# A change to a kernel

A Trainium2 kernel in raw Bass. Each change is traced through the code before it is run; then its result is given, and at the end why.

## The inputs

From the reference program:

~~~python
kernel_name = 'mk_adaln_ffn_d2_seqx_r4_a27a66'
~~~

The reference program's inputs, by name, type and shape:

~~~text
x: float32 [32, 64, 1024]
cond_128: float32 [32, 128]
fside_S_0: float32 [64]
L0_cond_weight: float32 [64, 16, 9]
L0_cond_c_weight: float32 [64, 128]
L0_ffn_w_up_codes: int32 [2818048]
L0_ffn_w_up_absmax: float32 [44032]
L0_ffn_b_up: float32 [2752]
L0_ffn_w_up_lora_a: float32 [1024, 16]
L0_ffn_w_up_lora_b: float32 [16, 2752]
L0_ffn_w_down_codes: int32 [2818048]
L0_ffn_w_down_absmax: float32 [44032]
L0_ffn_b_down: float32 [1024]
L0_ffn_w_down_lora_a: float32 [2752, 16]
L0_ffn_w_down_lora_b: float32 [16, 1024]
L1_cond_W0: float32 [128, 128]
L1_cond_b0: float32 [128]
L1_cond_W1: float32 [128, 128]
L1_cond_b1: float32 [128]
L1_cond_W2: float32 [128, 8]
L1_cond_b2: float32 [8]
L1_cond_weight: float32 [8, 64, 64, 1]
L1_cond_bias_k: float32 [8, 64]
L1_ffn_gate_w: float32 [8, 1024]
L1_ffn_gate_b: float32 [8]
L1_ffn_expert_w: float32 [8, 1024, 1024]
L1_ffn_expert_b: float32 [8, 1024]
~~~

## The kernel

This version passes the check below. Parts that the changes do not touch are left out, as marked.

~~~python
from contextlib import ExitStack
import concourse.bass as bass
import numpy as np
from concourse import mybir
F32 = mybir.dt.float32
F32R = mybir.dt.float32r
I32 = mybir.dt.int32
U32 = mybir.dt.uint32
ALU = mybir.AluOpType
ACT = mybir.ActivationFunctionType
AX = mybir.AxisListType
P = 128
B, CH, L = 32, 64, 1024
GROUPS, TAPS = 4, 9
GC = CH // GROUPS
J = P // GC
MB = L // J + 1
N = B * CH
HID = 2752
NT = -(-HID // P)
UNITS = NT // 2
CHUNK = 512
NC = N // CHUNK
CB = CHUNK // CH
JOBS = NC * UNITS
WT = 4 * UNITS
KT = L // P
R = 16
RS = 32
RK = 3 * RS
# ... lines 31 to 37 stand in the diff
SC = NS * ST // P
WIN = 4
# ... lines 40 to 58 left out
def wait(eng, sem, value):
    if isinstance(value, int) and value <= 0:
        return
    eng.wait_ge(sem, value)
# ... lines 63 to 68 left out
def program(nc, x_nat, x_conv, toep, cond_t, ctx_w_t, chan_bias, codes_up, codes_dn, am_up, am_dn, bias_up,
# ... lines 70 to 73 left out
    ctx = ExitStack()
    with ctx:
        def sem(name):
# ... lines 77 to 83 stand in the diff
        ident = sb(ctx, "ident", [P, P])
        ones = sb(ctx, "ones", [P, P])
        att_t = sb(ctx, "att_t", [E, B])
        logits = sb(ctx, "logits", [P, TILES, E])
        aggb = sb(ctx, "aggb", [P, TILES])
        gbs = sb(ctx, "gbs", [P, 1])
        pick = sb(ctx, "pick", [P, E])
# ... lines 91 to 133 stand in the diff
        z32 = sb(dyn, "z32", [P, 2, L])
        sb(dyn, "hidden_rest", [P, 2 * L])
        gts = sb(dyn, "gts", [P, KT, GQ])
        zt = sb(dyn, "zt", [P, L])
        bdg = sb(dyn, "bdg", [P, 2, P])
# ... lines 139 to 143 left out
        lora = sb(late, "lora", [RK, L], F32R)
        lora_t = sb(late, "lora_t", [RK, 2, P], F32R)
        lora_raw = sb(late, "lora_raw", [RK, P])
# ... lines 147 to 154 stand in the diff
        zth = sb(moe, "zth", [P, 2, KT, ST], F32R)
        ztl = sb(moe, "ztl", [P, 2, KT, ST], F32R)
        wraw = sb(moe, "wraw", [P, KT, L])
# ... lines 158 to 165 left out
        before = sb(moe, "before", [P, E, E])
# ... lines 167 to 187 left out
        xidx = sb(moe, "xidx", [P, 4], I32)
        moe.close()
# ... lines 190 to 202 stand in the diff
        lora_in, lora_split, lora_high_ready, lora_ready = (sem(n) for n in (
            "lora_in", "lora_split", "lora_high_ready", "lora_ready"))
        am_in = sem("am_in")
        head_ready, term_ready, term_added, scaled, ab_mm, w_ready, wh_ready, wl_ready = (sem(n) for n in (
            "head_ready", "term_ready", "term_added", "scaled", "ab_mm", "w_ready", "wh_ready", "wl_ready"))
        x1_in = [sem(f"x1_in{i}") for i in range(KT)]
        x1_used = sem("x1_used")
        up_mm, relu_done, hh_ready, hl_ready = sem("up_mm"), sem("relu_done"), sem("hh_ready"), sem("hl_ready")
        dn_mm, acc_added = sem("dn_mm"), sem("acc_added")
        bdg_in = [sem(f"bdg_in{i}") for i in range(2)]
# ... lines 213 to 226 left out
        xb_ready, y_ready = sem("xb_ready"), sem("y_ready")
        out_done = [sem(f"out_done{i}") for i in range(2)]
        act_passed, pool_passed, dve_passed = sem("act_passed"), sem("pool_passed"), sem("dve_passed")
        def whole(n):
            return wf[:, n // 4 % 2, n % 4]
        def high_part(n):
            return wh[:, 1 - n // 4 % 2, n % 4]
        def low_part(n):
            return wl[:, n // 4 % 2, n % 4]
        block = ctx.enter_context(nc.Block())
# ... lines 237 to 253 stand in the diff
                sp.dma_start(codes[:, n % 2], src[bass.ds(i * 4 + 2 * (n // 4) + n % 2, 1)].rearrange(
                    "a p n -> p (a n)")).then_inc(codes_in[n % 2], 16)
            def load_lora(i, n):
                wait(sp, lora_ready, i * 8 + n)
                src = lora_up_b if n % 4 < 2 else lora_dn_at
                sp.dma_start(lora_raw[:], src[bass.ds(i * 4 + 2 * (n // 4) + n % 2, 1)].rearrange(
                    "a r n -> (a r) n")).then_inc(lora_in, 16)
            def load_scales(i, n):
                t = i * 4 + 2 * (n // 4) + n % 2
                wait(sp, scaled, i * 8 + n)
                if n % 4 < 2:
                    sp.dma_start(am[:, 0:P].rearrange("p (o n) -> p o n", o=1), am_up[bass.ds(t, 1)].rearrange(
                        "a k (o n) -> (a k) o n", o=1).broadcast_to([16, 8, P])).then_inc(am_in, 16)
                else:
# ... lines 268 to 276 stand in the diff
                    else:
                        sp.wait_ge(up_mm, i * 8 + q)
                    sp.dma_start(ring[:, kt].rearrange("p s t -> p (s t)").bitcast(F32),
# ... lines 280 to 303 stand in the diff
                    if not isinstance(i, int) or i == 0 or k < 7:
                        load_codes(i, k + 5)
# ... lines 306 to 325 stand in the diff
                    wait(sp, wlr_ready, i * 16 + (8 * par + kt - 7))
                    sp.dma_start(wraw[:, kt], exp_w[bass.ds(e, 1), :, kt].rearrange("a p n -> p (a n)")).then_inc(wraw_in[kt], 16)
                wait(sp, xb_ready, i * 2 + (par - 1))
                sp.dma_start(ebs[:, par], exp_b[bass.ds(e, 1)].broadcast_to([P, L])).then_inc(eb_in[par], 16)
            sp.wait_ge(tiles_ready, 1)
# ... lines 331 to 335 left out
        def _(pool):
            last_row = pool.to_reg(N - 1)
            nc.gpsimd.memset(ident[:], 0.0).then_inc(ident_ready, 1)
            nc.gpsimd.memset(ones[:], 1.0).then_inc(ones_ready, 1)
# ... lines 340 to 367 stand in the diff
                    pool.dma_start(z_dram[bass.ds(i * 2 * P + k * P, P)], z32[:, k]).then_inc(z_stored[k], 16)
            pool.wait_ge(acc_added, TILES * UNITS)
# ... lines 370 to 407 left out
            def tile(i, s):
                left = NS if not isinstance(i, int) else NS - 2 * i - s
                if left > 3:
                    gather_z(i, s + 3)
                scatter(i, s)
                if left > 2:
                    gather_x(i, s + 2)
# ... lines 415 to 422 left out
            tile(NS // 2, 0)
            pool.wait_ge(out_done[0], 32 * (NS // 2 + 1))
# ... lines 425 to 443 stand in the diff
                    wait(act, dn_mm, i * 32 + 4 * (4 * unit + 4))
                look(whole(n), n, 0).then_inc(head_ready, 1)
            def ramps(i, n, terms):
                for m in terms:
                    e = NCH * n + m - 1
                    wait(act, term_added, i * (8 * NCH) + e - 1)
                    look(term[:, e % 2], n, m).then_inc(term_ready, 1)
            def lora_high(i, n):
                act.wait_ge(lora_in, i * 128 + 16 * (n + 1))
                wait(act, ab_mm, i * 8 + n - 1)
                nc.scalar.activation(lora_t[:, n % 2], lora_raw[:], ACT.Copy).then_inc(lora_high_ready, 1)
            def high(i, n):
                act.wait_ge(w_ready, i * 8 + n + 1)
                nc.scalar.activation(high_part(n), whole(n), ACT.Copy).then_inc(wh_ready, 1)
            def relu(i, q):
                act.wait_ge(up_mm, i * 8 + q + 1)
                act.sem_inc(act_passed, 1)
                for s in range(2):
                    nc.scalar.activation(bank[s], bank[s], ACT.Relu,
                                         bias=bup[:, bass.ds(i * 4 + 2 * (q // 4) + s, 1)]).then_inc(relu_done, 1)
                wait(act, dn_mm, i * 32 + 4 * (q - 1))
                act.wait_ge(relu_done, i * 16 + 2 * (q + 1))
# ... lines 466 to 518 stand in the diff
                relu(UNITS // 2, k + 1)
            act.wait_ge(aggb_ready, 2)
            def z_bias(i, p):
                act.wait_ge(z_mm, i * 2 + p + 1)
                wait(act, z_stored[p % 2], i * 16 + 16 * (p // 2))
                wait(act, z_tr, i * 2 + p - 1)
# ... lines 525 to 550 left out
                expert(i, 0, (i, 1))
                expert(i, 1, (i + 1, 0))
# ... lines 553 to 589 stand in the diff
                    dve.wait_ge(term_ready, i * (8 * NCH) + e + 1)
                    if m == 1:
# ... lines 592 to 605 left out
            def add_lora(i, n):
                dve.wait_ge(ab_mm, i * 8 + n + 1)
                dve.wait_ge(scaled, i * 8 + n + 1)
                nc.vector.tensor_tensor(whole(n), whole(n), pair[1][:], ALU.add).then_inc(w_ready, 1)
            def lora_low(i, n):
                dve.wait_ge(lora_high_ready, i * 8 + n + 1)
                nc.vector.tensor_tensor(lora_t[2 * RS:RK, n % 2], lora_raw[2 * RS:RK], lora_t[2 * RS:RK, n % 2],
                                        ALU.subtract).then_inc(lora_ready, 1)
            def low(i, n):
                dve.wait_ge(wh_ready, i * 8 + n + 1)
                nc.vector.tensor_tensor(low_part(n), whole(n), high_part(n), ALU.subtract).then_inc(wl_ready, 1)
            def hidden_low(i, q):
                dve.wait_ge(hh_ready, i * 8 + q + 1)
                h = 2 * (q % 2)
                nc.vector.tensor_tensor(hl[:, h:h + 2], pair[0][:].rearrange("p (s t) -> p s t", s=2), hh[:, h:h + 2],
                                        ALU.subtract).then_inc(hl_ready, 1)
            def add_down(i, q, j):
                dve.wait_ge(dn_mm, i * 32 + 4 * q + j + 1)
                if isinstance(i, int) and i == 0 and q < NC:
                    dve.wait_ge(acc_in[q], 16 * CT)
                else:
# ... lines 627 to 697 stand in the diff
                    scale(i, k + 4)
                    add_down(i, k, 2)
# ... lines 700 to 822 left out
        def _(pe):
            mm = nc.tensor.matmul
            def three(ps, ah, al, bh, bl, first, last):
                mm(ps, ah, bh, start=first, stop=False)
                mm(ps, ah, bl, start=False, stop=False)
# ... lines 828 to 864 stand in the diff
                wait(pe, w_ready, i * 8 + n)
                for h in range(2):
                    if n % 4 < 2:
                        for c in range(4):
                            ins = mm(bank[2 + h][:, c * P:(c + 1) * P], lora[:, (4 * h + c) * P:(4 * h + c + 1) * P],
                                     lora_t[:, n % 2], start=True, stop=True)
                    else:
                        ins = mm(bank[2 + h], lora_t[:, n % 2], lora[:, h * 512:(h + 1) * 512], start=True, stop=True)
                ins.then_inc(ab_mm, 1)
            def up(i, q, between=None):
# ... lines 875 to 889 stand in the diff
                    if kt == 3 and between:
                        lora_product(*between)
                return ins
            def down(i, q, between=None):
# ... lines 894 to 896 left out
                for j in range(CT):
                    wait(pe, acc_added, i * 32 + 4 * q + j - 1)
                    c = slice(j * P, (j + 1) * P)
                    for dh in range(2):
                        d = slice(dh * 512, (dh + 1) * 512)
                        for s in range(2):
                            n = 4 * (q // 4) + 2 + s
                            ins = three(bank[4 + 2 * (j % 2) + dh], hh[:, 2 * hp + s, c], hl[:, 2 * hp + s, c],
                                        high_part(n)[:, d], low_part(n)[:, d], s == 0, s == 1)
# ... lines 906 to 936 stand in the diff
                    ins = mm(bank[4 * (p % 2) + h], bdg[:, p % 2], rows, start=True, stop=True)
                ins.then_inc(z_mm, 1)
            def z_transposed(i, p):
                pe.wait_ge(z_ready, i * 2 + p + 1)
                wait(pe, zt_ready, i * 2 + p)
# ... lines 942 to 1007 left out
def layouts(x, cond_128, fside_S_0, L0_cond_weight, L0_cond_c_weight, L0_ffn_w_up_codes, L0_ffn_w_up_absmax,
# ... lines 1009 to 1017 left out
    x_conv = xp.reshape(B, GROUPS, GC, MB, J).transpose(2, 4, 0, 1, 3).reshape(P, B, GROUPS, MB)
    w = L0_cond_weight.reshape(GROUPS, GC, GC, TAPS)
    toep = np.zeros((GC, J, 2, GROUPS, J, GC), w.dtype)
# ... lines 1021 to 1030 left out
    kern = L1_cond_weight[..., 0]
    bias_up = padded(L0_ffn_b_up, 0, NT * P)
    bias_up[HID] = 1.0
    cd.reshape(NT * P, L)[HID] = len(NF4) - 1
    ad.reshape(2 * NT, L)[HID // 64] = L0_ffn_b_down
    lora_a = padded(L0_ffn_w_down_lora_a, 0, NT * P).reshape(NT, P, R).transpose(0, 2, 1)
# ... lines 1037 to 1050 stand in the diff
def kernel(**inputs):
    import concourse.bacc as bacc
# ... lines 1053 to 1061 left out
~~~

## The check

Each version is built for the chip and then run in the instruction-level simulator with its race detector on. The run must end, and the outputs must be finite and agree with the reference within bounds. A version can fail by a data race, a semaphore race, a deadlock, NaN or inf, wrong values, a read of memory that it has not written, or a refusal by the build. The simulator fills memory that was never written with NaN and refuses most reads of bytes that still belong to an earlier tile. The race detector takes semaphore waits and drains, with what follows from them, as order. Queue order serves between TensorE's matmuls and transposes, except in the row-tile case below; on another engine it does not order a compute instruction's write after an earlier compute instruction's read, whatever the distance. It also counts as data races, when nothing orders them, two engines on one PSUM bank and 32-partition quadrant, reads included; two matmuls from different row tiles of one tiling mode into one bank and quadrant; and two Pool instructions in which different Q7 cores both read or both write the same 16 partitions, the cores being counted from each operand's start partition. A wait on an engine's compute instruction covers its earlier compute instructions. Most reads of SBUF or PSUM bytes last written under another tensor's name are refused, padding included.

## Change 1, to the kernel above

~~~diff
--- before.py
+++ after.py
@@ -31,7 +31,7 @@
 E = 8
 TILES = N // P
 CT = TILES // NC
-CONV_ORDER = (1, 2, 3, 0)
+HB = B // 2
 GQ = 32
 ST = 256
 NS = (N + E * (ST - 1)) // ST
@@ -77,7 +77,7 @@
             return ctx.enter_context(nc.semaphore(name))
         def sb(stack, name, shape, dt=F32):
             return stack.enter_context(nc.sbuf_tensor(name, shape, dt))
-        bd_dram = nc.dram_tensor("pair_kernels", (TILES, P, P), F32, kind="Internal").ap()
+        bd_dram = nc.dram_tensor("batch_kernels", (B, CH, CH), F32, kind="Internal").ap()
         x1_dram = nc.dram_tensor("x1_parts", (NC, KT, P, 2 * CHUNK), F32, kind="Internal").ap()
         z_dram = nc.dram_tensor("z_rows", (N, L), F32, kind="Internal").ap()
         x_dram = nc.dram_tensor("x_rows", (N, L), F32, kind="Internal").ap()
@@ -91,43 +91,46 @@
         late = ExitStack()
         conv = ExitStack()
         stage1 = sb(conv, "stage1", [P, KT, 2, CHUNK], F32R)
-        kerns = sb(conv, "kerns", [E, CH, P])
+        with ExitStack() as early:
+            kerns = sb(early, "kerns", [E, CH * CH])
+            aggs = sb(early, "aggs", [B, CH * CH])
+        stage2 = sb(conv, "stage2", [P, KT, 2, CHUNK], F32R)
         conv.close()
         acc = sb(late, "acc", [P, TILES, L])
-        cprod = sb(conv, "cprod", [P, B, CH])
         cwt = sb(conv, "cwt", [P, CH])
         cbias = sb(conv, "cbias", [1, CH])
         kernb = sb(conv, "kernb", [E, P])
-        ct = sb(conv, "ct", [P, B])
+        ct = sb(conv, "ct", [P, P])
         w0s = sb(conv, "w0s", [P, P])
         w1s = sb(conv, "w1s", [P, P])
         w2s = sb(conv, "w2s", [P, E])
         b0s = sb(conv, "b0s", [P, 1])
         b1s = sb(conv, "b1s", [P, 1])
         b2s = sb(conv, "b2s", [1, E])
-        lora_f = sb(conv, "lora_f", [RK, L])
         hid1 = sb(conv, "hid1", [P, B])
         hid2 = sb(conv, "hid2", [P, B])
         satt = sb(conv, "satt", [B, 3 * E])
+        mask = sb(conv, "mask", [P, B])
+        ctxp = sb(conv, "ctxp", [P, CH], F32R)
+        lora_f = sb(conv, "lora_f", [RK, L])
+        tz0 = sb(conv, "tz0", [P, 2, GROUPS, P])
+        ctxd0 = sb(conv, "ctxd0", [P, HB, CH], F32R)
+        early_xcv = [sb(conv, f"early_xcv{i}", [P, 2, GROUPS, MB]) for i in range(1, 4)]
         conv.close()
         ring = sb(late, "ring", [P, KT, 2, CHUNK], F32R)
         low = ExitStack()
         wl = sb(low, "wl", [P, 2, 4, L], F32R)
         low.close()
-        sb(conv, "even_up", [P, 2, L])
-        xcv1 = sb(conv, "xcv1", [P, 2, GROUPS, MB])
+        sb(conv, "even_whole", [P, 4, L])
+        stage0 = sb(conv, "stage0", [P, KT, 2, CHUNK], F32R)
         conv.close()
-        sb(conv, "even_whole", [P, 4, L])
-        stage2 = sb(conv, "stage2", [P, KT, 2, CHUNK], F32R)
-        sb(conv, "even_up_high", [P, 2, L])
-        bds = sb(conv, "bds", [P, TILES, P])
+        sb(conv, "even_whole_too", [P, 4, L])
+        tz1 = sb(conv, "tz1", [P, 2, GROUPS, P])
+        ctxd1 = sb(conv, "ctxd1", [P, HB, CH], F32R)
+        late_xcv = [sb(conv, f"late_xcv{i}", [P, 2, GROUPS, MB]) for i in range(1, 4)]
         conv.close()
         wf = sb(late, "wf", [P, 2, 4, L])
         wh = sb(late, "wh", [P, 2, 4, L], F32R)
-        tz = sb(conv, "tz", [P, 2, GROUPS, P])
-        ctxb = sb(conv, "ctxb", [P, N])
-        x32 = sb(conv, "x32", [P, 2, KT, CH])
-        conv.close()
         hh = sb(late, "hh", [P, 4, CHUNK], F32R)
         hl = sb(late, "hl", [P, 4, CHUNK], F32R)
         dyn = ExitStack()
@@ -147,8 +150,9 @@
         bup = sb(late, "bup", [P, NT])
         xcv0 = sb(late, "xcv0", [P, 2, GROUPS, MB])
         late.close()
-        xcv = (xcv0, xcv1)
-        stages = (ring, stage1, stage2, stage1)
+        xcv = ((xcv0, *early_xcv), (xcv0, *late_xcv))
+        tz, ctxd = (tz0, tz1), (ctxd0, ctxd1)
+        stages = (stage0, stage1, stage2, ring)
         moe = ExitStack()
         whr = sb(moe, "whr", [P, 4, L], F32R)
         wlr = sb(moe, "wlr", [P, 4, L], F32R)
@@ -190,13 +194,14 @@
         pair = [ctx.enter_context(nc.psum_tensor(f"pair{i}", [P, 1024], F32)) for i in range(4)]
         bank = [pair[i // 2][:, i % 2 * 512:(i % 2 + 1) * 512] for i in range(8)]
         ident_ready, ones_ready = sem("ident_ready"), sem("ones_ready")
-        mlp_const, conv_const, ffn_const = sem("mlp_const"), sem("conv_const"), sem("ffn_const")
+        mlp_const, ffn_const = sem("mlp_const"), sem("ffn_const")
         mlp_mm, mlp_act, mlp_dve, att_ready = sem("mlp_mm"), sem("mlp_act"), sem("mlp_dve"), sem("att_ready")
-        agg_mm, agg_ready, bds_zero, bds_stored = sem("agg_mm"), sem("agg_ready"), sem("bds_zero"), sem("bds_stored")
+        agg_mm, agg_ready, aggs_stored, bdg_zero = sem("agg_mm"), sem("agg_ready"), sem("aggs_stored"), sem("bdg_zero")
         aggb_mm, aggb_ready = sem("aggb_mm"), sem("aggb_ready")
-        cprod_ready, ctx_mm, ctxb_ready = sem("cprod_ready"), sem("ctx_mm"), sem("ctxb_ready")
-        xcv_in = [sem(f"xcv_in{i}") for i in range(2)]
-        conv_mm, x32_ready, x1h_ready, x1l_ready = sem("conv_mm"), sem("x32_ready"), sem("x1h_ready"), sem("x1l_ready")
+        ctx_const, ctx_mm, ctx_split, mask_ready, ctxd_ready, tz_in = (sem(n) for n in (
+            "ctx_const", "ctx_mm", "ctx_split", "mask_ready", "ctxd_ready", "tz_in"))
+        xcv_in = [sem(f"xcv_in{i}") for i in range(4)]
+        conv_mm, x1h_ready, x1l_ready = sem("conv_mm"), sem("x1h_ready"), sem("x1l_ready")
         x1_stored = [sem(f"x1_stored{i}") for i in range(NC)]
         acc_in = [sem(f"acc_in{i}") for i in range(NC)]
         codes_in = [sem(f"codes_in{i}") for i in range(2)]
@@ -237,17 +242,12 @@
         MLP_CONSTS = 11
         @block.sync
         def _(sp):
-            for dst, src in ((ct[:], cond_t), (w0s[:], w0), (b0s[:], b0), (w1s[:], w1), (b1s[:], b1), (w2s[:], w2),
-                             (b2s[:], b2), (kerns[:], kern), (kernb[:], kern_b), (pick[:], gate_pick), (gbs[:], gate_b)):
-                sp.dma_start(dst, src).then_inc(mlp_const, 16)
-            for dst, src in ((cwt[:], ctx_w_t), (cbias[:], chan_bias), (tz[:], toep)):
-                sp.dma_start(dst, src).then_inc(conv_const, 16)
-            for dst, src in ((lora_f[:], lora_tab), (bup[:], bias_up)):
-                sp.dma_start(dst, src).then_inc(ffn_const, 16)
+            for dst, src in ((ct[:], cond_t), (cwt[:], ctx_w_t), (cbias[:], chan_bias)):
+                sp.dma_start(dst, src).then_inc(ctx_const, 16)
+            sp.dma_start(tz0[:], toep).then_inc(tz_in, 16)
             def load_pair(p):
-                wait(sp, conv_mm, 2 * p - 2)
-                b = CB * CONV_ORDER[2 * p // CB] + 2 * p % CB
-                sp.dma_start(xcv[p % 2][:], x_conv[:, b:b + 2]).then_inc(xcv_in[p % 2], 16)
+                wait(sp, conv_mm, 2 * p - 6)
+                sp.dma_start(xcv[p // 8][p % 4][:], x_conv[:, 2 * p:2 * p + 2]).then_inc(xcv_in[p % 4], 16)
             def load_codes(i, n):
                 wait(sp, term_ready, i * (8 * NCH) + NCH * (n - 1))
                 src = codes_up if n % 4 < 2 else codes_dn
@@ -268,9 +268,9 @@
                     sp.dma_start(am[:], am_dn[bass.ds(t, 1)].rearrange("a k (o n) -> (a k) o n", o=1)
                                  .broadcast_to([2, 64, L])).then_inc(am_in, 16)
             def load_x1(i, q):
-                if isinstance(i, int) and i == 0 and q < NC:
-                    sp.wait_ge(x1_stored[q], 16 * KT)
-                    sp.wait_ge(x1_stored[0], 16 * KT)
+                if isinstance(i, int) and i == 0 and q < 2 * NC:
+                    sp.wait_ge(x1_stored[q % NC], 16 * KT)
+                    sp.wait_ge(x1_stored[NC - 1], 16 * KT)
                 for kt in range(KT):
                     if kt < KT - 1:
                         sp.wait_ge(x1_used, i * (8 * (KT - 1)) + (KT - 1) * (q - 1) + kt + 1)
@@ -280,24 +280,30 @@
                                  x1_dram[q % NC, kt]).then_inc(x1_in[kt], 16)
             load_pair(0)
             load_codes(0, 0)
+            load_pair(1)
             load_lora(0, 0)
-            load_pair(1)
             load_codes(0, 1)
             load_scales(0, 0)
-            for p in range(2, B // 2):
+            for p in range(2, 7):
                 load_pair(p)
-                if p == 5:
-                    load_lora(0, 1)
-                if p == 10:
-                    load_scales(0, 1)
-                    load_codes(0, 2)
-                    load_lora(0, 2)
+            load_lora(0, 1)
+            load_scales(0, 1)
+            load_codes(0, 2)
+            load_pair(7)
+            load_pair(8)
+            load_lora(0, 2)
+            load_codes(0, 3)
             load_scales(0, 2)
-            load_codes(0, 3)
+            sp.wait_ge(up_mm, 1)
+            sp.wait_ge(x1_stored[0], 16 * KT)
+            sp.dma_start(tz1[:], toep).then_inc(tz_in, 16)
+            for p in range(9, 12):
+                load_pair(p)
             load_lora(0, 3)
-            load_x1(0, 1)
+            load_codes(0, 4)
             load_scales(0, 3)
-            load_codes(0, 4)
+            for p in range(12, B // 2):
+                load_pair(p)
             load_lora(0, 4)
             for i in rounds(sp, UNITS // 2, last=True):
                 for k in range(8):
@@ -306,20 +312,21 @@
                     load_scales(i, k + 4)
                     if not isinstance(i, int) or i == 0 or k < 7:
                         load_lora(i, k + 5)
-                    load_x1(i, k + 2)
+                    if not isinstance(i, int) or i > 0 or k + 2 >= NC:
+                        load_x1(i, k + 2)
             load_x1(UNITS // 2, 2)
             load_x1(UNITS // 2, 3)
             for t in range(TILES):
                 sp.wait_ge(acc_added, TILES * (UNITS - 1) + t + 1)
                 sp.dma_start(x_dram[t * P:(t + 1) * P], acc[:, t]).then_inc(x_stored[t % 2], 16)
-            sp.wait_ge(scaled, WT)
-            sp.wait_ge(ab_mm, WT)
+            sp.wait_ge(bdg_zero, 1)
             sp.dma_start(gts[:], gate_t).then_inc(gts_in, 16)
             for i in rounds(sp, TILES // 2):
                 for k in range(2):
                     wait(sp, z_mm, i * 2 + k - 1)
-                    sp.dma_start(bdg[:, k], bd_dram[bass.ds(i * 2 + k, 1)].rearrange(
-                        "a p n -> p (a n)")).then_inc(bdg_in[k], 16)
+                    for c in range(2):
+                        sp.dma_start(bdg[c * CH:(c + 1) * CH, k, c * CH:(c + 1) * CH], bd_dram[bass.ds(
+                            i * 4 + 2 * k + c, 1)].rearrange("a p n -> p (a n)")).then_inc(bdg_in[k], 16)
             def load_expert(i, par):
                 e = sp.value_load(eti[0:1, bass.ds(i * 2 + par, 1)], min_val=0, max_val=E - 1)
                 for kt in range(KT):
@@ -340,28 +347,31 @@
             pool.wait_ge(ident_ready, 1)
             nc.gpsimd.affine_select(out=ident[:], in_=ident[:], compare_op=ALU.not_equal, fill=1.0, base=0,
                                     pattern=[[-1, P]], channel_multiplier=1).then_inc(ident_ready, 1)
-            nc.gpsimd.memset(bds[:], 0.0).then_inc(bds_zero, 1)
             def store_x1(c):
-                pool.wait_ge(x1l_ready, CB * (CONV_ORDER.index(c) + 1))
+                pool.wait_ge(x1l_ready, CB * (c + 1))
                 for kt in range(KT):
                     pool.dma_start(x1_dram[c, kt], stages[c][:, kt].rearrange("p s t -> p (s t)").bitcast(F32)
                                    ).then_inc(x1_stored[c], 16)
             def load_rows(c):
                 for t in range(CT * c, CT * (c + 1)):
                     pool.dma_start(acc[:, t], x_nat[t * P:(t + 1) * P]).then_inc(acc_in[c], 16)
+            store_x1(0)
             store_x1(1)
+            pool.wait_ge(agg_ready, 8)
+            pool.dma_start(bd_dram.rearrange("b i o -> b (i o)"), aggs[:]).then_inc(aggs_stored, 16)
             store_x1(2)
-            pool.wait_ge(agg_ready, 8)
-            pool.dma_start(bd_dram.rearrange("q p n -> p q n"), bds[:]).then_inc(bds_stored, 16)
-            store_x1(3)
-            store_x1(0)
-            pool.wait_ge(x1_stored[3], 16 * KT)
+            pool.wait_ge(up_mm, 2)
             pool.wait_ge(x1_stored[1], 16 * KT)
             load_rows(0)
             load_rows(1)
-            pool.wait_ge(agg_mm, 4)
+            store_x1(3)
+            pool.wait_ge(up_mm, 3)
+            pool.wait_ge(x1_stored[2], 16 * KT)
             load_rows(2)
             load_rows(3)
+            pool.wait_ge(scaled, WT)
+            pool.wait_ge(ab_mm, WT)
+            nc.gpsimd.memset(bdg[:], 0.0).then_inc(bdg_zero, 1)
             for i in rounds(pool, TILES // 2):
                 for k in range(2):
                     wait(pool, z_ready, i * 2 + k + 1)
@@ -425,19 +435,35 @@
             pool.wait_ge(out_done[1], 32 * (NS // 2))
         @block.scalar
         def _(act):
-            act.wait_ge(mlp_mm, 1)
-            nc.scalar.activation(hid1[:], bank[4][:, 0:B], ACT.Gelu, bias=b0s[:, 0:1]).then_inc(mlp_act, 1)
-            act.wait_ge(mlp_mm, 2)
-            nc.scalar.activation(hid2[:], bank[5][:, 0:B], ACT.Gelu, bias=b1s[:, 0:1]).then_inc(mlp_act, 1)
-            act.wait_ge(mlp_dve, 2)
-            nc.scalar.activation(satt[:, 0:E], bank[6][0:B, 0:E], ACT.Exp, bias=satt[:, 2 * E:2 * E + 1],
-                                 accum_out=satt[:, 2 * E + 1:2 * E + 2]).then_inc(mlp_act, 1)
+            for dst, src in ((lora_f[:], lora_tab), (bup[:], bias_up)):
+                act.dma_start(dst, src).then_inc(ffn_const, 16)
+            for dst, src in ((w0s[:], w0), (b0s[:], b0), (w1s[:], w1), (b1s[:], b1), (w2s[:], w2), (b2s[:], b2),
+                             (kerns[:], kern), (kernb[:], kern_b), (pick[:], gate_pick), (gbs[:], gate_b)):
+                act.dma_start(dst, src).then_inc(mlp_const, 16)
+            act.wait_ge(ctx_mm, 1)
+            nc.scalar.activation(ctxp[:], bank[3][:, 0:CH], ACT.Copy).then_inc(ctx_split, 1)
+            def perceptron(step):
+                if step == 0:
+                    act.wait_ge(mlp_mm, 1)
+                    nc.scalar.activation(hid1[:], bank[0][:, 0:B], ACT.Gelu, bias=b0s[:, 0:1]).then_inc(mlp_act, 1)
+                elif step == 1:
+                    act.wait_ge(mlp_mm, 2)
+                    nc.scalar.activation(hid2[:], bank[1][:, 0:B], ACT.Gelu, bias=b1s[:, 0:1]).then_inc(mlp_act, 1)
+                else:
+                    act.wait_ge(mlp_dve, 2)
+                    nc.scalar.activation(satt[:, 0:E], bank[2][0:B, 0:E], ACT.Exp, bias=satt[:, 2 * E:2 * E + 1],
+                                         accum_out=satt[:, 2 * E + 1:2 * E + 2]).then_inc(mlp_act, 1)
+            def aggregated(j):
+                act.wait_ge(agg_mm, j + 1)
+                nc.scalar.activation(aggs[:, j * 512:(j + 1) * 512], bank[j % 2][0:B], ACT.Copy).then_inc(agg_ready, 1)
             def look(out, n, m):
                 sign, scale, bend = TERMS[m]
                 return nc.scalar.activation(out, codes[:, n % 2], ACT.Relu, scale=scale, bias=-scale * bend)
             def head(i, n):
                 act.wait_ge(codes_in[n % 2], i * 64 + 16 * (n // 2 + 1))
                 unit = n // 4 - 2
+                if isinstance(i, int) and i == 0 and n == 4:
+                    act.wait_ge(conv_mm, B)
                 if n % 4 < 2:
                     wait(act, up_mm, i * 8 + 4 * unit + 4)
                 else:
@@ -466,53 +492,63 @@
                 h = 2 * (q % 2)
                 nc.scalar.activation(hh[:, h:h + 2], pair[0][:].rearrange("p (s t) -> p s t", s=2), ACT.Copy).then_inc(hh_ready, 1)
             def conv_high(k):
-                c, col = CONV_ORDER[k // CB], k % CB * CH
-                act.wait_ge(x32_ready, k + 1)
-                nc.scalar.activation(stages[c][:, :, 0, col:col + CH], x32[:, k % 2], ACT.Copy).then_inc(x1h_ready, 1)
+                c, col = k // CB, k % CB * CH
+                act.wait_ge(conv_mm, k + 1)
+                nc.scalar.activation(stages[c][:, :, 0, col:col + CH], bank[4 + k % 4].rearrange("p (j o) -> p j o", j=J),
+                                     ACT.Copy).then_inc(x1h_ready, 1)
             act.wait_ge(ffn_const, 32)
-            nc.scalar.activation(lora[:], lora_f[:], ACT.Copy).then_inc(lora_split, 1)
-            lora_high(0, 0)
-            for g in range(8):
-                if g == 3:
+            for k in range(HB):
+                conv_high(k)
+                if k < 3:
+                    perceptron(k)
+                if k == 0:
+                    head(0, 0)
+                    ramps(0, 0, (1,))
+                elif k < 7:
+                    ramps(0, 0, (k + 1,))
+                elif k == 7:
+                    head(0, 1)
+                elif k < 15:
+                    ramps(0, 1, (k - 7,))
+                if k == 3:
+                    nc.scalar.activation(lora[:], lora_f[:], ACT.Copy).then_inc(lora_split, 1)
+                    lora_high(0, 0)
+                if k == 9:
                     lora_high(0, 1)
-                if g == 6:
-                    lora_high(0, 2)
-                if CONV_ORDER[g // 2] == 3:
-                    act.wait_ge(x1_stored[1], 16 * KT)
-                n = g // 4
-                for k in range(4):
-                    conv_high(4 * g + k)
-                    if k == 1:
-                        if g % 4 == 0:
-                            head(0, n)
-                        else:
-                            ramps(0, n, (3 * (g % 4),) if g % 4 < 3 else ())
-                if g % 4 == 0:
-                    ramps(0, n, (1, 2))
-                elif g % 4 == 1:
-                    ramps(0, n, (4, 5))
-                elif g % 4 == 2:
-                    ramps(0, n, (7,))
-                else:
-                    high(0, n)
-            act.wait_ge(conv_mm, B)
-            act.wait_ge(bds_stored, 16)
-            lora_high(0, 3)
+                if k == 10:
+                    high(0, 0)
+                if k >= 8:
+                    aggregated(k - 8)
             head(0, 2)
-            ramps(0, 2, range(1, 7))
+            lora_high(0, 2)
+            ramps(0, 2, (1,))
+            high(0, 1)
+            ramps(0, 2, range(2, 8))
             relu(0, 0)
-            ramps(0, 2, (7,))
-            head(0, 3)
-            ramps(0, 3, (1,))
-            high(0, 2)
-            ramps(0, 3, range(2, 8))
+            act.wait_ge(aggs_stored, 16)
+            for k in range(HB, HB + CB):
+                conv_high(k)
+                if k == HB:
+                    head(0, 3)
+                    lora_high(0, 3)
+                if k < HB + 7:
+                    ramps(0, 3, (k - HB + 1,))
+                if k == HB + 1:
+                    high(0, 2)
+            high(0, 3)
+            relu(0, 1)
+            for k in range(HB + CB, B):
+                conv_high(k)
             for i in rounds(act, UNITS // 2):
                 for k in range(8):
-                    high(i, k + 3)
+                    early = isinstance(i, int) and k == 0
+                    if not early:
+                        high(i, k + 3)
                     lora_high(i, k + 4)
                     head(i, k + 4)
                     ramps(i, k + 4, range(1, 7))
-                    relu(i, k + 1)
+                    if not early:
+                        relu(i, k + 1)
                     ramps(i, k + 4, (7,))
             high(UNITS // 2, 3)
             for k in range(3):
@@ -553,37 +589,39 @@
             expert(NS // 2, 0, None)
         @block.vector
         def _(dve):
-            dve.wait_ge(mlp_mm, 3)
-            nc.vector.reduce_max(satt[:, 2 * E + 2:2 * E + 3], bank[6][0:B, 0:E], AX.X).then_inc(mlp_dve, 1)
-            dve.wait_ge(mlp_dve, 1)
-            nc.vector.tensor_scalar(satt[:, 2 * E:2 * E + 1], satt[:, 2 * E + 2:2 * E + 3], -1.0, None,
-                                    ALU.mult).then_inc(mlp_dve, 1)
-            dve.wait_ge(mlp_act, 3)
-            nc.vector.reciprocal(satt[:, 2 * E + 3:2 * E + 4], satt[:, 2 * E + 1:2 * E + 2]).then_inc(mlp_dve, 1)
-            dve.wait_ge(mlp_dve, 3)
-            nc.vector.tensor_scalar(satt[:, E:2 * E], satt[:, 0:E], satt[:, 2 * E + 3:2 * E + 4], None,
-                                    ALU.mult).then_inc(mlp_dve, 1)
-            dve.wait_ge(mlp_mm, 4)
-            nc.vector.tensor_copy(att_t[:], bank[7][0:E, 0:B]).then_inc(att_ready, 1)
-            dve.wait_ge(conv_const, 48)
-            cb = ct[:].rearrange("p (b o) -> p b o", o=1).broadcast_to([P, B, CH])
-            cw = cwt[:].rearrange("p (b o) -> p b o", b=1).broadcast_to([P, B, CH])
-            nc.vector.tensor_tensor(cprod[:], cb, cw, ALU.mult).then_inc(cprod_ready, 1)
-            for h in range(NC):
-                dve.wait_ge(ctx_mm, h + 1)
-                nc.vector.tensor_copy(ctxb[:, h * 512:(h + 1) * 512], bank[h]).then_inc(ctxb_ready, 1)
-            dve.wait_ge(ctxb_ready, NC)
-            dve.wait_ge(aggb_mm, 1)
-            for c in range(2):
-                rows = slice(64 * c, 64 * c + 64)
-                nc.vector.tensor_copy(aggb[rows, :], bank[6][rows, 0:B].rearrange("p (q c) -> p q c", c=2)[:, :, c]).then_inc(aggb_ready, 1)
-            def pair_kernels(i):
-                dve.wait_ge(agg_mm, i + 1)
-                dve.wait_ge(bds_zero, 1)
-                for c in range(2):
-                    rows = slice(64 * c, 64 * c + 64)
-                    src = bank[6 + i % 2][rows, :].rearrange("p (o q c) -> p q o c", q=TILES, c=2)[:, :, :, c]
-                    nc.vector.tensor_copy(bds[rows, :, 64 * c + 16 * i:64 * c + 16 * i + 16], src).then_inc(agg_ready, 1)
+            def perceptron(step):
+                if step == 0:
+                    dve.wait_ge(mlp_mm, 3)
+                    nc.vector.reduce_max(satt[:, 2 * E + 2:2 * E + 3], bank[2][0:B, 0:E], AX.X).then_inc(mlp_dve, 1)
+                    dve.wait_ge(mlp_dve, 1)
+                    nc.vector.tensor_scalar(satt[:, 2 * E:2 * E + 1], satt[:, 2 * E + 2:2 * E + 3], -1.0, None,
+                                            ALU.mult).then_inc(mlp_dve, 1)
+                elif step == 1:
+                    dve.wait_ge(mlp_act, 3)
+                    nc.vector.reciprocal(satt[:, 2 * E + 3:2 * E + 4], satt[:, 2 * E + 1:2 * E + 2]).then_inc(mlp_dve, 1)
+                    dve.wait_ge(mlp_dve, 3)
+                    nc.vector.tensor_scalar(satt[:, E:2 * E], satt[:, 0:E], satt[:, 2 * E + 3:2 * E + 4], None,
+                                            ALU.mult).then_inc(mlp_dve, 1)
+                elif step == 2:
+                    dve.wait_ge(mlp_mm, 4)
+                    nc.vector.tensor_copy(att_t[:], bank[0][0:E, 0:B]).then_inc(att_ready, 1)
+                else:
+                    dve.wait_ge(aggb_mm, 1)
+                    for c in range(2):
+                        rows = slice(64 * c, 64 * c + 64)
+                        nc.vector.tensor_copy(aggb[rows, :], bank[1][rows, 0:B].rearrange(
+                            "p (q c) -> p q c", c=2)[:, :, c]).then_inc(aggb_ready, 1)
+            dve.wait_ge(ident_ready, 2)
+            nc.vector.tensor_tensor(mask[:], ident[:, 0:B], ident[:, B:2 * B], ALU.add).then_inc(mask_ready, 1)
+            dve.wait_ge(ctx_split, 1)
+            nc.vector.tensor_tensor(ctxp[B:2 * B], bank[3][B:2 * B, 0:CH], ctxp[B:2 * B], ALU.subtract).then_inc(ctx_split, 1)
+            dve.wait_ge(ctx_split, 2)
+            dve.wait_ge(mask_ready, 1)
+            def context(h):
+                nc.vector.tensor_tensor(ctxd[h][:], ctxp[:].rearrange("p (b o) -> p b o", b=1).broadcast_to([P, HB, CH]),
+                                        mask[:, h * HB:(h + 1) * HB].rearrange("p (b o) -> p b o", o=1).broadcast_to([P, HB, CH]),
+                                        ALU.mult).then_inc(ctxd_ready, 1)
+            context(0)
             def add_ramps(i, n, terms):
                 for m in terms:
                     e = NCH * n + m - 1
@@ -627,71 +665,68 @@
                     dve.wait_ge(acc_added, i * 32 + 4 * (q - NC) + j + 1)
                 a = acc[:, CT * (q % NC) + j]
                 nc.vector.tensor_tensor(a, a, pair[2 + j % 2][:], ALU.add).then_inc(acc_added, 1)
-            def conv_sum(k):
-                dve.wait_ge(conv_mm, k + 1)
-                wait(dve, x1l_ready, k - 1)
-                col = (CB * CONV_ORDER[k // CB] + k % CB) * CH
-                cx = ctxb[:, col:col + CH].rearrange("p (j g o) -> p j g o", j=1, g=GROUPS)
-                nc.vector.tensor_tensor(x32[:, k % 2].rearrange("p j (g o) -> p j g o", g=GROUPS),
-                                        bank[4 + k % 2].rearrange("p (g j o) -> p j g o", g=GROUPS, j=J),
-                                        cx.broadcast_to([P, J, GROUPS, GC]), ALU.add).then_inc(x32_ready, 1)
             def conv_low(k):
-                c, col = CONV_ORDER[k // CB], k % CB * CH
+                c, col = k // CB, k % CB * CH
                 dve.wait_ge(x1h_ready, k + 1)
-                nc.vector.tensor_tensor(stages[c][:, :, 1, col:col + CH], x32[:, k % 2], stages[c][:, :, 0, col:col + CH],
-                                        ALU.subtract).then_inc(x1l_ready, 1)
-            dve.wait_ge(lora_split, 1)
-            nc.vector.tensor_tensor(lora[RS:2 * RS], lora_f[RS:2 * RS], lora[RS:2 * RS], ALU.subtract).then_inc(lora_split, 1)
-            lora_low(0, 0)
-            for g in range(8):
-                n = g // 4
-                if g == 3:
+                nc.vector.tensor_tensor(stages[c][:, :, 1, col:col + CH], bank[4 + k % 4].rearrange("p (j o) -> p j o", j=J),
+                                        stages[c][:, :, 0, col:col + CH], ALU.subtract).then_inc(x1l_ready, 1)
+            for k in range(HB):
+                conv_low(k)
+                if 2 <= k <= 5:
+                    perceptron(k - 2)
+                if k == 4:
+                    dve.wait_ge(lora_split, 1)
+                    nc.vector.tensor_tensor(lora[RS:2 * RS], lora_f[RS:2 * RS], lora[RS:2 * RS],
+                                            ALU.subtract).then_inc(lora_split, 1)
+                    lora_low(0, 0)
+                if 1 <= k < 8:
+                    add_ramps(0, 0, (k,))
+                elif k == 8:
+                    scale(0, 0)
+                elif k == 9:
+                    add_lora(0, 0)
+                elif k >= 10:
+                    add_ramps(0, 1, (k - 9,))
+                if k == 10:
                     lora_low(0, 1)
-                if g == 6:
-                    lora_low(0, 2)
-                for k in range(4):
-                    conv_sum(4 * g + k)
-                    if k:
-                        conv_low(4 * g + k - 1)
-                if g % 4 == 0:
-                    add_ramps(0, n, (1,))
-                    conv_low(4 * g + 3)
-                    add_ramps(0, n, (2,))
-                    if n:
-                        low(0, 0)
-                elif g % 4 == 1:
-                    add_ramps(0, n, (3,))
-                    conv_low(4 * g + 3)
-                    add_ramps(0, n, (4, 5))
-                elif g % 4 == 2:
-                    add_ramps(0, n, (6,))
-                    conv_low(4 * g + 3)
-                    add_ramps(0, n, (7,))
-                    scale(0, n)
-                else:
-                    conv_low(4 * g + 3)
-                    add_lora(0, n)
-                if 1 <= g <= 4:
-                    pair_kernels(g - 1)
+                elif k == 11:
+                    low(0, 0)
+            add_ramps(0, 1, (7,))
+            scale(0, 1)
+            add_lora(0, 1)
+            add_ramps(0, 2, (1,))
+            lora_low(0, 2)
             low(0, 1)
-            lora_low(0, 3)
-            add_ramps(0, 2, range(1, 7))
-            hidden_low(0, 0)
-            add_ramps(0, 2, (7,))
+            add_ramps(0, 2, range(2, 8))
             scale(0, 2)
             add_lora(0, 2)
-            add_ramps(0, 3, (1,))
-            low(0, 2)
-            add_ramps(0, 3, range(2, 8))
+            dve.wait_ge(up_mm, 1)
+            dve.wait_ge(x1_stored[0], 16 * KT)
+            context(1)
+            hidden_low(0, 0)
+            for k in range(HB, HB + CB):
+                conv_low(k)
+                if k < HB + 7:
+                    add_ramps(0, 3, (k - HB + 1,))
+                if k == HB + 1:
+                    lora_low(0, 3)
+                    low(0, 2)
             scale(0, 3)
             add_lora(0, 3)
+            low(0, 3)
+            hidden_low(0, 1)
+            for k in range(HB + CB, B):
+                conv_low(k)
             for i in rounds(dve, UNITS // 2):
                 for k in range(8):
+                    early = isinstance(i, int) and k == 0
                     add_ramps(i, k + 4, (1,))
-                    low(i, k + 3)
+                    if not early:
+                        low(i, k + 3)
                     lora_low(i, k + 4)
                     add_ramps(i, k + 4, range(2, 7))
-                    hidden_low(i, k + 1)
+                    if not early:
+                        hidden_low(i, k + 1)
                     add_down(i, k, 0)
                     add_ramps(i, k + 4, (7,))
                     add_down(i, k, 1)
@@ -828,37 +863,46 @@
                 return mm(ps, al, bh, start=False, stop=last)
             pe.wait_ge(ident_ready, 2)
             pe.wait_ge(ones_ready, 1)
-            pe.wait_ge(mlp_const, 16 * MLP_CONSTS)
-            mm(bank[4][:, 0:B], w0s[:], ct[:], start=True, stop=True).then_inc(mlp_mm, 1)
-            pe.wait_ge(mlp_act, 1)
-            mm(bank[5][:, 0:B], w1s[:], hid1[:], start=True, stop=True).then_inc(mlp_mm, 1)
-            pe.wait_ge(mlp_act, 2)
-            mm(bank[6][0:B, 0:E], hid2[:], w2s[:], start=True, stop=False)
-            mm(bank[6][0:B, 0:E], ones[0:1, 0:B], b2s[:], start=False, stop=True).then_inc(mlp_mm, 1)
-            pe.wait_ge(mlp_dve, 4)
-            nc.tensor.transpose(bank[7][0:E, 0:B], satt[:, E:2 * E], ident[0:B, 0:B]).then_inc(mlp_mm, 1)
-            pe.wait_ge(att_ready, 1)
-            mm(bank[6][:, 0:B], kernb[:], att_t[:], start=True, stop=True).then_inc(aggb_mm, 1)
-            pe.wait_ge(cprod_ready, 1)
-            for h in range(NC):
-                mm(bank[h], ones[:], cprod[:, h * CB:(h + 1) * CB], start=True, stop=False)
-                mm(bank[h], ones[0:1, :], cbias[:].rearrange("p (b o) -> p b o", b=1).broadcast_to([1, CB, CH]),
-                   start=False, stop=True).then_inc(ctx_mm, 1)
-            def aggregate(i):
-                if i == 0:
+            pe.wait_ge(ctx_const, 48)
+            mm(bank[3][:, 0:CH], ct[:], cwt[:], start=True, stop=False)
+            mm(bank[3][:, 0:CH], ones[0:1, :], cbias[:], start=False, stop=True).then_inc(ctx_mm, 1)
+            def perceptron(step):
+                if step == 0:
+                    pe.wait_ge(mlp_const, 16 * MLP_CONSTS)
+                    mm(bank[0][:, 0:B], w0s[:], ct[:, 0:B], start=True, stop=True).then_inc(mlp_mm, 1)
+                elif step == 1:
+                    pe.wait_ge(mlp_act, 1)
+                    mm(bank[1][:, 0:B], w1s[:], hid1[:], start=True, stop=True).then_inc(mlp_mm, 1)
+                elif step == 2:
+                    pe.wait_ge(mlp_act, 2)
+                    mm(bank[2][0:B, 0:E], hid2[:], w2s[:], start=True, stop=False)
+                    mm(bank[2][0:B, 0:E], ones[0:1, 0:B], b2s[:], start=False, stop=True).then_inc(mlp_mm, 1)
+                elif step == 3:
+                    pe.wait_ge(mlp_dve, 4)
+                    nc.tensor.transpose(bank[0][0:E, 0:B], satt[:, E:2 * E], ident[0:B, 0:B]).then_inc(mlp_mm, 1)
+                else:
+                    pe.wait_ge(att_ready, 1)
+                    mm(bank[1][:, 0:B], kernb[:], att_t[:], start=True, stop=True).then_inc(aggb_mm, 1)
+            def aggregate(j):
+                if j == 0:
                     pe.wait_ge(aggb_ready, 2)
-                wait(pe, agg_ready, 2 * (i - 1))
-                for o in range(16):
-                    ins = mm(bank[6 + i % 2][:, o * B:(o + 1) * B], kerns[:, 16 * i + o], att_t[:], start=True, stop=True)
-                ins.then_inc(agg_mm, 1)
+                wait(pe, agg_ready, j - 1)
+                mm(bank[j % 2][0:B], att_t[:], kerns[:, j * 512:(j + 1) * 512], start=True, stop=True).then_inc(agg_mm, 1)
             def conv(k):
+                h, p = k // HB, k // 2
                 if k % 2 == 0:
-                    pe.wait_ge(xcv_in[k // 2 % 2], 16 * (k // 4 + 1))
-                wait(pe, x32_ready, k - 1)
+                    pe.wait_ge(xcv_in[p % 4], 16 * (p // 4 + 1))
+                if k % HB == 0:
+                    pe.wait_ge(tz_in, 16 * (h + 1))
+                    pe.wait_ge(ctxd_ready, h + 1)
+                wait(pe, x1l_ready, k - 3)
+                whole_bank = bank[4 + k % 4].rearrange("p (j o) -> p j o", j=J)
+                mm(whole_bank, ones[:].bitcast(F32R), ctxd[h][:, k % HB:k % HB + 1].broadcast_to([P, J, CH]),
+                   start=True, stop=False)
                 for g in range(GROUPS):
                     for d in range(2):
-                        ins = mm(bank[4 + k % 2][:, g * P:(g + 1) * P], xcv[k // 2 % 2][:, k % 2, g, d:d + P], tz[:, d, g],
-                                 start=d == 0, stop=d == 1)
+                        ins = mm(whole_bank[:, :, g * GC:(g + 1) * GC], xcv[h][p % 4][:, k % 2, g, d:d + P], tz[h][:, d, g],
+                                 start=False, stop=g == GROUPS - 1 and d == 1)
                 ins.then_inc(conv_mm, 1)
             def lora_product(i, n):
                 pe.wait_ge(lora_ready, i * 8 + n + 1)
@@ -875,15 +919,17 @@
                 pe.wait_ge(wl_ready, i * 8 + 4 * (q // 4) + 2)
                 wait(pe, hl_ready, i * 8 + q)
                 for kt in range(KT):
-                    if isinstance(i, int) and i == q == 0:
+                    if isinstance(i, int) and i == 0 and q < NC:
+                        parts = stages[q]
                         if kt == 0:
-                            pe.wait_ge(x1l_ready, B)
+                            pe.wait_ge(x1l_ready, CB * (q + 1))
                     else:
-                        pe.wait_ge(x1_in[kt], i * 128 + 16 * q)
+                        parts = ring
+                        pe.wait_ge(x1_in[kt], i * 128 + 16 * (q - NC + 1))
                     for s in range(2):
                         c = slice(kt * P, (kt + 1) * P)
                         n = 4 * (q // 4) + s
-                        ins = three(bank[s], high_part(n)[:, c], low_part(n)[:, c], ring[:, kt, 0], ring[:, kt, 1],
+                        ins = three(bank[s], high_part(n)[:, c], low_part(n)[:, c], parts[:, kt, 0], parts[:, kt, 1],
                                     kt == 0, kt == KT - 1)
                     if kt < KT - 1:
                         ins.then_inc(x1_used, 1)
@@ -906,31 +952,36 @@
                     ins.then_inc(dn_mm, 1)
                     if j == 1 and between:
                         lora_product(*between)
-            for g in range(8):
-                for k in range(4):
-                    conv(4 * g + k)
-                if g == 0:
-                    pe.wait_ge(ctxb_ready, NC)
+            for k in range(HB):
+                conv(k)
+                if k < 5:
+                    perceptron(k)
+                elif k == 6:
                     pe.wait_ge(lora_split, 2)
                     lora_product(0, 0)
-                if 1 <= g <= 4:
-                    aggregate(g - 1)
-                if g == 4:
+                if k >= 8:
+                    aggregate(k - 8)
+                if k == 12:
                     lora_product(0, 1)
-            lora_product(0, 2)
-            up(0, 0).then_inc(up_mm, 1)
             pe.wait_ge(agg_ready, 8)
+            up(0, 0, (0, 2)).then_inc(up_mm, 1)
+            for k in range(HB, HB + CB):
+                conv(k)
+                if k == HB + 4:
+                    lora_product(0, 3)
             for i in rounds(pe, UNITS // 2):
                 for k in range(8):
-                    first = isinstance(i, int) and k == 0
-                    up(i, k + 1, (0, 3) if first else None).then_inc(up_mm, 1)
+                    up(i, k + 1).then_inc(up_mm, 1)
+                    if isinstance(i, int) and k == 0:
+                        for b in range(HB + CB, B):
+                            conv(b)
                     down(i, k, (i, k + 4))
             for k in range(NC):
                 if k < NC - 1:
                     up(UNITS // 2, k + 1).then_inc(up_mm, 1)
                 down(UNITS // 2, k)
             def z_product(i, p):
-                pe.wait_ge(bdg_in[p % 2], i * 16 + 16 * (p // 2 + 1))
+                pe.wait_ge(bdg_in[p % 2], i * 32 + 32 * (p // 2 + 1))
                 wait(pe, z_ready, i * 2 + p - 1)
                 for h in range(2):
                     rows = acc[:, bass.ds(i * 2 + p, 1), h * 512:(h + 1) * 512].rearrange("p a l -> p (a l)")
@@ -1037,14 +1088,14 @@
     lora_b = padded(L0_ffn_w_up_lora_b, 1, NT * P).reshape(R, NT, P).transpose(1, 0, 2)
     nothing = np.zeros_like(lora_a)
     return dict(
-        x_nat=x.reshape(N, L), x_conv=x_conv, toep=toep.reshape(P, 2, GROUPS, P), cond_t=cond_128.T,
+        x_nat=x.reshape(N, L), x_conv=x_conv, toep=toep.reshape(P, 2, GROUPS, P), cond_t=np.tile(cond_128.T, (1, P // B)),
         ctx_w_t=L0_cond_c_weight.T, chan_bias=fside_S_0.reshape(1, CH), codes_up=cu.reshape(NT, P, L), codes_dn=cd,
         am_up=au, am_dn=ad, bias_up=bias_up.reshape(NT, P).T,
         lora_tab=np.concatenate([L0_ffn_w_up_lora_a.reshape(P, J, R).transpose(2, 1, 0).reshape(R, L),
                                  L0_ffn_w_down_lora_b] * 3),
         lora_up_b=np.concatenate([lora_b, nothing] * 3, 1), lora_dn_at=np.concatenate([nothing, lora_a] * 3, 1), w0=L1_cond_W0, b0=L1_cond_b0.reshape(P, 1), w1=L1_cond_W1,
         b1=L1_cond_b1.reshape(P, 1), w2=L1_cond_W2, b2=L1_cond_b2.reshape(1, E),
-        kern=np.concatenate([kern, kern], 2), kern_b=np.concatenate([L1_cond_bias_k] * 2, 1),
+        kern=kern.transpose(0, 2, 1).reshape(E, CH * CH), kern_b=np.concatenate([L1_cond_bias_k] * 2, 1),
         gate_t=padded(L1_ffn_gate_w.T.reshape(KT, P, E).transpose(1, 0, 2), 2, GQ),
         gate_b=padded(L1_ffn_gate_b, 0, P).reshape(P, 1), gate_pick=np.tile(np.eye(GQ, E, dtype=np.float32), (P // GQ, 1)),
         exp_w=L1_ffn_expert_w.transpose(0, 2, 1).reshape(E, KT, P, L).transpose(0, 2, 1, 3), exp_b=L1_ffn_expert_b)
~~~

### Trace

1. Hunks in order.
- Constants: `CONV_ORDER` goes, `HB = 16` comes.
- `bd_dram` becomes (32, 64, 64).
- SBUF: `kerns`/`aggs` under `stage2`; `mask`, `ctxp`, `ctxd0/1`, `tz0/1`, `early_xcv`, `late_xcv`, `stage0`; `cprod`, `bds`, `ctxb`, `x32` go.
- Tuples `xcv`, `tz`, `ctxd`, `stages`.
- Semaphores: `conv_const`, `cprod_ready`, `x32_ready` and others go; `ctx_const`, `ctx_split`, `ctxd_ready`, `tz_in`, `aggs_stored`, `bdg_zero` come.
- SP: constant loads are split and the perceptron's constants leave; the `load_pair` window is four; `tz1` is loaded later; `bdg` is loaded as two blocks.
- Pool: store order changes, `aggs` is stored, `bdg` is zeroed.
- ScalarE: issues the `ffn_const` and `mlp_const` DMAs, copies context and aggregates, and takes conv high parts from banks 4 to 7.
- VectorE: builds `mask`, `ctxp`, `ctxd`; takes conv low parts straight from PSUM.
- TensorE: context product in bank 3, perceptron in banks 0 to 2, aggregates in banks 0 and 1, conv interleaved with `up`.
- `layouts`: `cond_t` is tiled four times and `kern` reordered.

2. Memory overlay. `stage1` is 8·2·512·4 = 32 KiB. `kerns` and `aggs` are 4096·4 = 16 KiB each, and `stage2` reuses those 32 KiB. Does a conv write land on `kerns` or `aggs` too early? Chunk 2 begins at k = 16, and ScalarE runs `act.wait_ge(aggs_stored, 16)` before `conv_high(16)`. The store follows `agg_ready` 8, hence every aggregate matmul that reads `kerns`. VectorE's low part waits on `x1h_ready`. The overlay is ordered.

3. The region later held by `ring` (32 KiB). `ctxd0`, `tz0` and `lora_f` take 4 KiB each, and the three `early_xcv` take 3·2·4·129·4 = 12384 bytes. The small tensors add about 3.3 KiB. The total stays below 32 KiB, so the region holds. `ring` as chunk 3's stage is first written at k = 24, after the matmuls of k < 16 and `up(0, 1)` on TensorE.

4. `wl` and `wf` start at one base because `low` and both `conv` stacks close before `wf`. `stage0` spans 16 to 48 KiB from it: the second slot of `wf` and the first of `wh`. Do early weights hit it? For n < 4, `whole(n)` uses slot 0 and `high_part(n)` slot 1, at 48 to 64 KiB. `head(0, 4)` writes slot 1 of `wf`, and the added `act.wait_ge(conv_mm, B)` stands before it. `tz1` and `ctxd1` over `stage0` wait for `up_mm` 1 and `x1_stored[0]`. These close.

5. Context. TensorE waits `ctx_const` 48: three DMAs (`ct`, `cwt`, `cbias`), 3·16 = 48. The product in bank 3 gives each batch row on partitions b, b+32, b+64, b+96, since `cond_t` is tiled. ScalarE copies all rows to `ctxp`, then VectorE replaces rows 32 to 63 with the residual after `ctx_split` 1. `mask` has ones at rows b and b+32, so the ones-product in conv sums high and low parts. Bank 3 is read by ScalarE and then VectorE, ordered by `ctx_split`. It holds.

6. Conv accumulation. The first matmul of a bank has `start=True` over all 512 columns, the remaining eight `start=False`, and the last has `stop`. The Trainium skill says a matmul without the first flag adds where the bit is set, and the first one covered every column. Bank 4 + k % 4 is reused after `wait(pe, x1l_ready, k - 3)`: for k = 4 the value 1, the completion of `conv_low(0)`. That in turn follows `conv_high(0)`. No bank conflict here.

7. Perceptron constants. TensorE in `perceptron(0)`: `pe.wait_ge(mlp_const, 16 * MLP_CONSTS)`. The context line above SP's block reads `MLP_CONSTS = 11`, with no change mark. The threshold is 176. Is it still met?
- Former producers: `ct, w0s, b0s, w1s, b1s, w2s, b2s, kerns, kernb, pick, gbs`, 11 DMAs, 176.
- New producers on ScalarE's queue: `w0s, b0s, w1s, b1s, w2s, b2s, kerns, kernb, pick, gbs`, 10 DMAs.
`ct` now increments `ctx_const`. The Trainium skill's DMA page has each completion add 16 in total, so the sum ends at 160. The former count matched 176 exactly, so no unseen increment made part of it. The other semaphores touched (`ctx_const`, `ffn_const`, `tz_in`) do not feed `mlp_const`.

8. Following that wait. TensorE issues the context pair, then `conv(0)`: `xcv_in[0]` 16, `tz_in` 16 and `ctxd_ready` 1 are all reachable. Then `perceptron(0)` stops at 160 < 176 for ever. ScalarE finishes `conv_high(0)` and stops at `act.wait_ge(mlp_mm, 1)`. VectorE finishes `conv_low(0)`, then `conv_low(1)` waits for `x1h_ready` 2. Pool waits for `x1l_ready` 8 in `store_x1(0)`. SP's `load_pair(4)` needs `conv_mm` 2, and only one conv is issued. Nothing else can raise `mlp_const`, so every engine is stuck.

9. Could something fail before this point? The operands executed earlier include `ct`, `cwt`, `ones`, `cbias`, `ident`, `mask`, `ctxp`, `ctxd0`, `tz0`, `xcv0`. Each is written under its own name and waited for: `ones_ready` 1 and `ident_ready` 2 on TensorE, `ident_ready` 2 on VectorE, `mask_ready` 1 before `context(0)`. `context(0)` reads `ctxp` after `ctx_split` 2. No unordered pair appears in that prefix.

10. Build rules. `ones[:].bitcast(F32R)` is a new operand beside the F32R `ctxd`. Its dtypes agree in size, and 1.0 is exact in any rounding. Whether the builder objects to reading a memset float tile as F32R is not stated, so only a small doubt remains. The conv output `whole_bank[:, :, g * GC:(g + 1) * GC]` is 8·16 = 128 columns in one bank, matching 128 moving columns. The aggregate output `bank[j % 2][0:B]` is 512 columns, one bank, which is legal.

11. Later places, briefly. `bdg` now gets two DMAs per slot, and `z_product` waits `i * 32 + 32 * (p // 2 + 1)`; the counts match. `x1_in` is first used at q = 4 with 16·(4 − 3) = 16, and the first `load_x1` in the rounds is at k + 2 = 4, so that matches. The `aggs` columns run in o-major order: `kern.transpose(0, 2, 1)` gives (out, in) or (in, out) by layout, and it is never reached.

12. Weighing. The only certain fault is the missing sixteenth-step: 10 DMAs against a wait sized for 11, met by TensorE right after its first conv on every schedule. The doubt in step 10 would be met earlier, but nothing printed supports a refusal. The forecast is a hang at `pe.wait_ge(mlp_const, 16 * MLP_CONSTS)`.

Verdict before the run: it deadlocks (chance of passing: 3 in 100).

### Result

The version deadlocked.

~~~text
DeadlockException: Deadlock detected!
simulate(): machine quiescent with 55 timeline(s) still parked — deadlock:
  core 0 I-1309: parked on SemWait { wait: SyncWait { sync_type: semaphore, id: 126, ant_name: Some("x1l_ready"), wait_mode: sem_ge_imm, wait_value: Some(8), wait_reg: None }, receive_overhead_ns: 8 }
  core 0 I-1608: parked on SemWait { wait: SyncWait { sync_type: semaphore, id: 104, ant_name: Some("mlp_mm"), wait_mode: sem_ge_imm, wait_value: Some(1), wait_reg: None }, receive_overhead_ns: 8 }
  core 0 I-2804: parked on SemWait { wait: SyncWait { sync_type: semaphore, id: 125, ant_name: Some("x1h_ready"), wait_mode: sem_ge_imm, wait_value: Some(2), wait_reg: None }, receive_overhead_ns: 7 }
[cut]
~~~

## Trying a fix

Step 7 found it: `MLP_CONSTS` still counts 11, so 176 meets 160. The message's `mlp_mm` 1, `x1h_ready` 2 and `x1l_ready` 8 are step 8's ScalarE, VectorE and Pool waits; the rest is cut. The patch also closes a second, hidden gap, named in the forecast.

~~~diff
--- before.py
+++ after.py
@@ -240,5 +240,5 @@
             return wl[:, n // 4 % 2, n % 4]
         block = ctx.enter_context(nc.Block())
-        MLP_CONSTS = 11
+        MLP_CONSTS = 10
         @block.sync
         def _(sp):
@@ -976,4 +976,5 @@
                         for b in range(HB + CB, B):
                             conv(b)
+                        pe.wait_ge(x1l_ready, B)
                     down(i, k, (i, k + 4))
             for k in range(NC):
~~~

Ten DMAs now meet 160; `ct` is covered by `ctx_const` 48. `conv(31)` waits only for `x1l_ready` 28, yet `down(0, 0)` then writes banks 4 to 7, where convs 28 to 31 may still be read. The added wait for 32 orders those reads and cannot deadlock: the last conv parts need no later TensorE work. Left-out lines and numeric bounds remain a moderate risk. Chance of passing: 80 in 100.

The patched version passed the check.

The run confirms that 160 is met and that nothing behind the first deadlock fails with both edits in place; the patched version was not run on a chip. The `mlp_const` line cures the fault and gives up nothing. The wait for `x1l_ready` 32 keeps `down(0, 0)` from starting before the last conv parts. No run left it out with `MLP_CONSTS` at 10, so its need is not proven, and it rests partly on left-out lines of `down`.

## Why change 1 failed

The deciding rule is arithmetic in the code: a wait above the sum of all increments never passes. A chip would hang too; the Trainium skill's page on debugging hangs names unsatisfiable semaphore waits as a cause. In the first kernel `ct` brought the producers to eleven, and TensorE's wait for `x1l_ready` B in `up(0, 0)` stood before every `down`.

The trace in hindsight. The forecast before the run was right; step 7 decided it, and step 8 placed the parks.

Step 12 is false in "the missing sixteenth-step": what is missing is one DMA's increment of 16. Step 6 is right about the reuse of banks 4 to 7 by `conv`, but it left out their reuse by `down`, which no printed line of change 1 orders after the last reads of the conv results. No run showed that race, and left-out lines of `down` could bear on it.

The failing run already settles the doubt in step 10: the version was built and simulated, so `ones[:].bitcast(F32R)` was not refused. Step 11 is false in "o-major order". The first kernel takes `kerns[:, 16 * i + o]` for output channel 16 * i + o, so the output channel came first in `kern`, and `kern.transpose(0, 2, 1)` puts the input channel first. That matches the store's `b i o -> b (i o)`, and the patched version, whose outputs agree with the reference within bounds, bears it out.

To carry over. When a change moves loads from one semaphore to another, recount the producers of each semaphore and compare the sum with every wait, including a constant that stands in unchanged lines.
